# A change to a kernel

A Trainium2 kernel in raw Bass. Each change is traced through the code before it is run; then its result is given, and at the end why.

## The inputs

The reference program's inputs, by name, type and shape:

~~~text
x: float32 [8, 100, 256]
ctx_2048: float32 [8, 1444, 256]
mask_1xSxS2_ff0: float32 [1, 100, 1444]
g_xattn: float32 [2]
g_ffn: float32 [2]
L0_xattn_Wq: float32 [256, 2048]
L0_xattn_bq: float32 [2048]
L0_xattn_Wk: float32 [256, 512]
L0_xattn_bk: float32 [512]
L0_xattn_Wv: float32 [256, 512]
L0_xattn_bv: float32 [512]
L0_xattn_Wo: float32 [2048, 256]
L0_xattn_qn_w: float32 [128]
L0_xattn_kn_w: float32 [128]
L0_ffn_gate_weight: float32 [8, 256]
L0_ffn_wi: float32 [8, 256, 1024]
L0_ffn_wo: float32 [8, 1024, 256]
L1_xattn_Wq: float32 [256, 256]
L1_xattn_bq: float32 [256]
L1_xattn_Wkv: float32 [256, 512]
L1_xattn_bkv: float32 [512]
L1_xattn_Wp: float32 [256, 256]
L1_xattn_bp: float32 [256]
L1_ffn_Wr: float32 [8, 256]
L1_ffn_Wg: float32 [8, 176, 256]
L1_ffn_Wu: float32 [8, 176, 256]
L1_ffn_Wd: float32 [8, 256, 176]
L1_ffn_Wsg: float32 [352, 256]
L1_ffn_Wsu: float32 [352, 256]
L1_ffn_Wsd: float32 [256, 352]
~~~

## The kernel

This version passes the check below. Parts that the changes do not touch are left out, as marked.

~~~python
from contextlib import ExitStack
import numpy as np
import concourse.bass as bass
from concourse import mybir
F32 = mybir.dt.float32
BF16 = mybir.dt.bfloat16
I16 = mybir.dt.int16
I32 = mybir.dt.int32
ALU = mybir.AluOpType
ACT = mybir.ActivationFunctionType
AX = mybir.AxisListType
P = 128
BANK = 512
B = 8
S = 100
T = B * S
NT = -(-T // P)
TR = T - (NT - 1) * P
SE = 1444
D = 256
DC = D // P
# ... lines 22 to 25 left out
class Space:
# ... lines 27 to 33 left out
    def sb(self, name, shape, dt=F32):
        return self.ctx.enter_context(self.nc.sbuf_tensor(f"{self.stage}_{name}", shape, dt))
    def ps(self, name, shape, dt=F32):
        return self.ctx.enter_context(self.nc.psum_tensor(f"{self.stage}_{name}", shape, dt))
    def sem(self, name):
        self.sems.append(self.nc.alloc_semaphore(f"{self.stage}_{name}"))
        return self.sems[-1]
class Chain:
    def __init__(self, eng, sem, base=0):
        self.eng, self.sem, self.base, self.n = eng, sem, base, 0
# ... lines 44 to 47 left out
def wait_apart(eng, sem, value, passed):
    eng.wait_ge(sem, value)
    eng.sem_inc(passed, 1)
# ... lines 51 to 55 left out
        sp = Space(nc, ctx, "const")
# ... lines 57 to 65 left out
def layer_norm(nc, stage, ident, x_src, add_src, gate, x_dst, xnT, xrow=None):
    with ExitStack() as ctx:
        sp = Space(nc, ctx, stage)
# ... lines 69 to 71 left out
        add = sp.sb("add", [P, NT, D]) if add_src is not None else None
# ... lines 73 to 76 left out
        dve_own, sqrted, normed, turned, evac, stored, var_ready = (
# ... lines 78 to 138 left out
        def _(pe):
# ... lines 140 to 142 left out
            for j in range(4):
                c, n0 = j // 2, 4 * (j % 2)
                tiles = range(n0, min(n0 + 4, NT))
                for n in tiles:
                    rows = P if n < NT - 1 else TR
                    at = (n - n0) * P
# ... lines 149 to 151 left out
NH, NKV, HD = 16, 4, 128
# ... lines 153 to 155 left out
def attention0(nc, ident, xnT, ctxT, mask, Wq, bq, Wk, bk, Wv, bv, Wo, qn_w, kn_w, out):
# ... lines 157 to 165 left out
    with ExitStack() as ctx:
        sp = Space(nc, ctx, "a0")
# ... lines 168 to 178 left out
        cx = sp.sb("ctx", [P, DC, SE])
# ... lines 180 to 191 left out
        psum = sp.ps("banks", [P, 8, BANK])
        flat = psum[:, :, :].rearrange("p b n -> p (b n)")
        bank = [psum[:, i, :] for i in range(8)]
# ... lines 195 to 208 left out
        passed = sp.sem("passed")
        after = [[(False, c - 2)] if c >= 2 else [] for c in range(KC + 2)]
# ... lines 211 to 254 left out
        def _(pe):
            pe.wait_ge(wq_in, 16)
            with pe.Fori(0, B) as b:
# ... lines 258 to 277 left out
                def transpose(unit):
# ... lines 279 to 282 left out
                    to = bank[6 + i % 2]
# ... lines 284 to 294 left out
                def scores(h, n):
                    if n == 0 and h >= 2:
                        pe.wait_ge(max_done, NH * b + h - 1)
                    at, w = parts[n]
# ... lines 299 to 324 left out
                def turn(h, g):
# ... lines 326 to 328 left out
                    last = [u for u in range(unit) if turn_bank(u) == turn_bank(unit)]
# ... lines 330 to 333 left out
                    to = bank[turn_bank(unit)]
# ... lines 335 to 380 left out
        def _(dve):
# ... lines 382 to 386 left out
            with dve.Fori(0, B) as b:
# ... lines 388 to 393 left out
                for c in range(KC + 2):
                    if c >= 2:
                        at = (slice(0, rows_of(c - 2)), slice((c - 2) * NKV, (c - 1) * NKV))
# ... lines 397 to 405 left out
                    if 1 <= c <= KC:
                        at = (slice(0, rows_of(c - 1)), slice((c - 1) * NKV, c * NKV))
# ... lines 408 to 429 left out
                def maximum(h):
# ... lines 431 to 433 left out
                    dve.tensor_tensor_reduce(prob[:, h % 2, :], score_of[h % 2], maskt[:, :], 1.0, -HUGE,
                                             ALU.add, ALU.max, soft[:, 0, h:h + 1]).then_inc(max_found, 1)
                    dve.wait_ge(max_found, NH * b + h + 1)
                    dve.tensor_scalar(soft[:, 1, h:h + 1], soft[:, 0, h:h + 1], -1.0, None,
                                      ALU.mult).then_inc(max_done, 1)
# ... lines 439 to 441 left out
                for h in range(NH):
                    dve.wait_ge(pt_ready, NG * NH * b + NG * h + 2)
                    dve.wait_ge(pv_done, NG * NH * b + max(NG * (h - 1) + 2, 0))
                    dve.tensor_copy(PT[:, 1, :], bank[turn_bank(NG * h + 1)][:, 0:TG * S]).then_inc(pt_evac_dve, 1)
                    dve.wait_ge(exp_done, NH * b + h + 1)
# ... lines 447 to 449 left out
                    dve.tensor_scalar(orow[:, h, :], BO[0:S, 0:HD], soft[:, 3, h:h + 1], None,
                                      ALU.mult).then_inc(o_evac, 1)
# ... lines 452 to 454 left out
                dve.wait_ge(stored, 16 * b)
                dve.tensor_copy(ores[:, :], bank[4][0:S, 0:D]).then_inc(wo_evac, 1)
        @block.scalar
        def _(act):
            act.wait_ge(set_up, 1)
            with act.Fori(0, B) as b:
# ... lines 461 to 466 left out
                for c in range(len(after)):
# ... lines 468 to 478 left out
                    if 1 <= c <= KC:
                        at = (slice(0, rows_of(c - 1)), slice((c - 1) * NKV, c * NKV))
                        act.wait_ge(k_var, KC * b + c)
                        act.activation(kstat[at[0], 2, at[1]], kstat[at[0], 1, at[1]], ACT.Sqrt).then_inc(k_sd, 1)
# ... lines 483 to 494 left out
                def exponential(h):
                    act.wait_ge(max_done, NH * b + h + 1)
                    act.activation(prob[:, h % 2, :], prob[:, h % 2, :], ACT.Exp, bias=soft[:, 1, h:h + 1],
                                   accum_out=soft[:, 2, h:h + 1]).then_inc(exp_done, 1)
                exponential(0)
                for h in range(NH):
                    for g in (0, 2):
# ... lines 502 to 504 left out
                        if g < NG - 1:
                            act.copy(PT[:, g, :], of[:, 0:TG * S]).then_inc(pt_evac_act, 1)
                            if h + 1 < NH:
                                exponential(h + 1)
                        else:
                            act.copy(PT[:, g, 0:(TG - 1) * S], of[:, 0:(TG - 1) * S])
                            act.copy(PT[0:KR, g, (TG - 1) * S:], of[0:KR, (TG - 1) * S:TG * S]).then_inc(pt_evac_act, 1)
                for n in range(4):
                    act.wait_ge(ot_ready, 4 * b + n + 1)
                    act.copy(QO[:, 4 * n:4 * n + 4, :].rearrange("p h s -> p (h s)"),
                             bank[n][:, 0:4 * S]).then_inc(ot_evac, 1)
# ... lines 516 to 518 left out
def route(own, pe_logits, exped, logits, gate, small, top, E, index_weight):
# ... lines 520 to 528 left out
    dve.nop().then_inc(exped[0], 1)
# ... lines 530 to 542 left out
def moe0(nc, ident, ones, xnT, xrow, gateT, wi, wo, out):
# ... lines 544 to 546 left out
    with ExitStack() as ctx:
        sp = Space(nc, ctx, "m0")
        gw = sp.sb("gw", [P, DC, E0])
        before = sp.sb("before", [P, P])
# ... lines 551 to 563 left out
        psum = sp.ps("banks", [P, 8, BANK])
        bank = [psum[:, i, :] for i in range(8)]
# ... lines 566 to 568 left out
        (set_up, loaded, logits_ready, to_exp, exp_done, own_, masked, ranked, spread, xd_ready, xd_evac,
         dt_ready, dt_evac, h_ready, gelu_done, e_ready, e_evac, ans_ready, ans_evac, stored,
         pool_own) = (sp.sem(n) for n in names)
        w_in = [sp.sem(f"w_in{j}") for j in range(NS)]
# ... lines 573 to 576 left out
        def _(pool):
            pool.memset(before[:, :], 1.0).then_inc(pool_own, 1)
# ... lines 579 to 582 left out
            pool.wait_ge(pool_own, 1)
# ... lines 584 to 586 left out
        def _(sync):
# ... lines 588 to 597 left out
            sync.dma_start(full, ans[:, 0:NT - 1, :]).then_inc(stored, 16)
            sync.dma_start(rest, ans[0:TR, NT - 1, :]).then_inc(stored, 16)
            sync.wait_ge(stored, 32)
        @block.vector
        def _(dve):
# ... lines 603 to 607 left out
            dve.nop().then_inc(masked, 1)
# ... lines 609 to 620 left out
            for n in range(NT):
                dve.tensor_tensor(disp[:, n, :, :], slot_is[:, n, :].unsqueeze(1).to_broadcast([P, E0, CAP]),
                                  kept[:, n, :].unsqueeze(2).to_broadcast([P, E0, CAP]),
                                  ALU.mult).then_inc(spread, 1)
            for j in range(4):
                k, half = j // 2, j % 2
                dve.wait_ge(xd_ready, j + 1)
                dve.tensor_copy(xd[:, k, 4 * half:4 * half + 4, :].rearrange("p e c -> p (e c)"),
                                bank[2 + j][:, 0:W4]).then_inc(xd_evac, 1)
            for e in range(E0):
                for half in range(2):
                    w = min(4, NT - 4 * half)
                    cols = min(w * P, T - 4 * P * half)
                    dve.wait_ge(dt_ready, 2 * e + half + 1)
                    dve.tensor_copy(dispT[:, e, 4 * P * half:4 * P * half + cols],
                                    bank[6 + half][0:CAP, 0:cols]).then_inc(dt_evac, 1)
            with dve.Fori(0, E0 // 2) as i:
                for j in range(2):
                    dve.wait_ge(e_ready, NS + 2 * i + j + 1)
                    dve.tensor_copy(eo[:, bass.ds(2 * i + j, 1), :].rearrange("p a d -> p (a d)"),
                                    bank[4 + j][0:CAP, 0:D]).then_inc(e_evac, 1)
            for n in range(NT):
                dve.wait_ge(ans_ready, n + 1)
                dve.tensor_scalar(ans[:, n, :], bank[n % 2][:, 0:D], small[:, 4, n:n + 1], None,
                                  ALU.mult).then_inc(ans_evac, 1)
        @block.scalar
        def _(act):
            act.wait_ge(to_exp, 1)
            act.activation(gate[:, 2], gate[:, 2], ACT.Exp).then_inc(exp_done, 1)
            with act.Fori(0, E0 // 2) as i:
                for j in range(2):
                    if j == 0:
                        act.wait_ge(e_ready, NS + 2 * i)
                    for half in range(2):
                        act.wait_ge(h_ready, 4 * i + 2 * j + half + 1)
                        act.activation(hid[:, j, 4 * half:4 * half + 4, :].rearrange("p c s -> p (c s)"),
                                       bank[half + 2 * j][:, 0:W4], ACT.Gelu).then_inc(gelu_done, 1)
        @block.tensor
        def _(pe):
            pe.nop().then_inc(e_ready, NS)
# ... lines 661 to 728 left out
def moe1(nc, xnT, WrT, Wgu, Wd, out):
    FN = F1 // FC1
    with ExitStack() as ctx:
        sp = Space(nc, ctx, "m1")
# ... lines 733 to 743 left out
        psum = sp.ps("banks", [P, 8, BANK])
        bank = [psum[:, i, :] for i in range(8)]
        names = ("set_up", "loaded", "logits_ready", "to_exp", "exp_done", "own", "w_in0", "w_in1", "g_ready", "u_ready",
                 "silu_done", "gu_done", "o_ready", "o_done", "wcol_in", "stored", "weighted")
        (set_up, loaded, logits_ready, to_exp, exp_done, own_, w_in0, w_in1, g_ready, u_ready, silu_done, gu_done,
         o_ready, o_done, wcol_in, stored, weighted) = (sp.sem(n) for n in names)
# ... lines 750 to 761 left out
        def _(sync):
# ... lines 763 to 770 left out
            sync.dma_start(full, acc[:, 0:NT - 1, :]).then_inc(stored, 16)
            sync.dma_start(rest, acc[0:TR, NT - 1, :]).then_inc(stored, 16)
            sync.wait_ge(stored, 32)
        @block.scalar
        def _(act):
            act.wait_ge(to_exp, 1)
            act.activation(gate[:, 2], gate[:, 2], ACT.Exp).then_inc(exp_done, 1)
            with act.Fori(0, NX1 // 2) as i:
                for j in range(2):
                    for q in range(NQ):
# ... lines 781 to 786 left out
                        act.activation(silu[:, q % 2, :], bank[q % 2][0:FC1, 0:TH], ACT.Silu).then_inc(silu_done, 1)
        @block.vector
        def _(dve):
# ... lines 790 to 794 left out
            dve.tensor_tensor(weight[:, :, 0:E1], prob_, masks[0], ALU.mult).then_inc(weighted, 1)
            dve.wait_ge(weighted, 1)
            with dve.Fori(0, NX1 // 2) as i:
# ... lines 798 to 800 left out
                for j in range(2):
                    for q in range(NQ):
# ... lines 803 to 808 left out
                        dve.tensor_tensor(gu[:, c, half * TH:(half + 1) * TH], silu[:, q % 2, :],
                                          bank[2 + q % 2][0:FC1, 0:TH], ALU.mult).then_inc(gu_done, 1)
                    if j == 0:
                        dve.wait_ge(wcol_in, i + 1)
                    for n in range(NT):
# ... lines 814 to 817 left out
                        dve.scalar_tensor_tensor(out=acc[0:rows, n, :], in0=bank[4 + n % 4][0:rows, 0:D],
                                                 scalar=wcol[0:rows, j, n:n + 1], in1=acc[0:rows, n, :],
                                                 op0=ALU.mult, op1=ALU.add).then_inc(o_done, 1)
        @block.tensor
        def _(pe):
            pe.nop().then_inc(o_ready, NT)
# ... lines 824 to 831 left out
            with pe.Fori(0, NX1 // 2) as i:
                for j in range(2):
# ... lines 834 to 846 left out
                    for n in range(NT):
                        rows = P if n < NT - 1 else TR
                        pe.wait_ge(o_done, 2 * NT * i + max(NT * j + n - 3, 0))
                        for c in range(FN):
                            mm = pe.matmul(bank[4 + n % 4][0:rows, 0:D], gu[:, c, n * P:n * P + rows],
                                           wd[:, j, c, :], start=(c == 0), stop=(c == FN - 1))
# ... lines 853 to 874 stand in the diff
        w = sp.sb("w", [P, DC, 2 * C])
        bias = sp.sb("bias", [P, 2 * C])
# ... lines 877 to 883 stand in the diff
        ksplit = sp.sb("ksplit", [P, 2, 2, H1, 2, HD1], F16)
        kT = sp.sb("kT", [P, 2, 4, BANK], F16)
        vabs = sp.sb("vabs", [P, NR, C])
        vmax = sp.sb("vmax", [P, C])
        vcol = sp.sb("vcol", [P, DC, 3])
# ... lines 889 to 894 left out
        xps = sp.ps("xp", [P, 2, BANK])
        names = ("w_in", "cx_used", "kv_ready", "k_evac", "v_evac", "v_added", "own", "khat_done", "hi_done", "split",
                 "turned", "t_evac", "vm_ready", "vt_ready", "vd_done", "vs_ready", "stored", "id_done", "v_done", "sv_done")
        (w_in, cx_used, kv_ready, k_evac, v_evac, v_added, own_, khat_done, hi_done, split, turned, t_evac, vm_ready, vt_ready,
         vd_done, vs_ready, stored, id_done, v_done, sv_done) = (sp.sem(n) for n in names)
        passed = sp.sem("passed")
# ... lines 901 to 911 stand in the diff
            sync.dma_start(bias[:, :], bkv.to_broadcast([P, 2 * C])).then_inc(w_in, 16)
            def load(r, m):
                sync.wait_ge(cx_used, NM * r + m + 1)
                at = m * BANK
                sync.dma_start(cx[:, :, at:at + width[m]],
                               ctxT[:, :, bass.ds(r * RK + at, width[m])].rearrange("c p n -> p c n")
                               ).then_inc(cx_in[m], 16)
            def store(r, m):
                sync.wait_ge(t_evac, NPAIR * r + 2 * (m + 1))
                for i in range(4):
                    dst = k_dram.rearrange("(q i) (g r) n -> i g r q n", i=4, g=NR)
                    dst = dst[i, bass.ds(r, 1), :, :, m * BANK:m * BANK + width[m]].rearrange("a r q n -> (a r) q n")
                    sync.dma_start(dst, kT[32 * i:32 * i + 32, m % 2, :, 0:width[m]]).then_inc(stored_k[m % 2], 16)
            for m in range(NM):
                load(0, m)
            with sync.Fori(0, NR - 1) as r:
                for m in range(NM):
                    store(r, m)
                    load(r + 1, m)
            for m in range(NM):
                store(NR - 1, m)
            sync.wait_ge(sv_done, 1)
            sync.dma_start(sv_dram.rearrange("(c p) a -> p c a", p=P), vcol[:, :, 1:2],
                           allow_slow_non_contiguous=True).then_inc(stored, 16)
            for j in range(NR):
# ... lines 937 to 956 stand in the diff
                    i = pool.tensor_tensor(ksplit[0:n, u % 2, c, :, 1, :], kh[:, c], ksplit[0:n, u % 2, c, :, 0, :],
                                           ALU.subtract)
# ... lines 959 to 965 stand in the diff
                                       bias[0:n, C:2 * C].unsqueeze(1).to_broadcast([n, count, C]),
                                       ALU.add).then_inc(v_added, 1)
                    if u:
                        lower(r, u - 1)
                lower(r, NPAIR - 1)
        @block.tensor
        def _(pe):
            pe.nop().then_inc(cx_used, NM)
            pe.wait_ge(w_in, 32)
# ... lines 975 to 981 stand in the diff
                        for q in range(4):
                            mm = pe.transpose(tps[:, u % 2, c, q, 0:n],
                                              ksplit[0:n, u % 2, c, 4 * q:4 * q + 4].rearrange("p h s d -> p (h s d)"),
# ... lines 985 to 1000 stand in the diff
                        pe.nop().then_inc(cx_used, 1)
                    if u >= 2:
                        turn(u - 2)
                turn(NPAIR - 2)
                turn(NPAIR - 1)
# ... lines 1006 to 1009 left out
            pe.wait_ge(vd_done, 1)
            for k in range(DC):
                mm = pe.matmul(xps[:, 1, k * P:(k + 1) * P], ones[:, :], vdiag[:, k, :], start=True, stop=True)
            mm.then_inc(vs_ready, 1)
# ... lines 1014 to 1030 stand in the diff
                    act.wait_ge(khat_done, NPAIR * r + u + 1)
                    act.wait_ge(turned, NPAIR * r + max(u - 1, 0))
                    act.copy(ksplit[0:n, u % 2, 0:count, :, 0, :].rearrange("p c h d -> p (c h) d"),
                             khat[0:n, u % 2, 0:count * C].rearrange("p (g d) -> p g d", d=HD1)).then_inc(hi_done, 1)
                    if u >= 2:
                        out_of_psum(r, u - 2)
                out_of_psum(r, NPAIR - 2)
                out_of_psum(r, NPAIR - 1)
        @block.vector
        def _(dve):
            dve.wait_ge(w_in, 32)
            OWN = 5
            def magnitudes(j):
                dve.wait_ge(v_added, NPAIR * (j + 1))
                dve.tensor_reduce(vabs[:, j, :], vrow[:, j * CH:(j + 1) * CH, :].rearrange("p c d -> p d c"), AX.X,
                                  ALU.max, apply_absolute_value=True).then_inc(abs_done, 1)
# ... lines 1047 to 1053 stand in the diff
                    dve.wait_ge(kv_ready, NPAIR * r + u + 1)
                    i = dve.tensor_tensor(k_.rearrange("p (c n) -> p c n", c=count), kps[0:n, b, 0:count, :],
                                          bias[0:n, 0:C].unsqueeze(1).to_broadcast([n, count, C]), ALU.add)
                    i.then_inc(k_evac, 1)
                    dve.wait_ge(k_evac, NPAIR * r + u + 1)
                    own(dve.tensor_reduce(st[:, 0, 0:H], by_head(k_), AX.X, ALU.max, apply_absolute_value=True))
                    own(dve.tensor_scalar(st[:, 1, 0:H], st[:, 0, 0:H], 1.0 / 127.0, 1e-8, ALU.mult, ALU.max))
                    own(dve.reciprocal(st[:, 2, 0:H], st[:, 1, 0:H]))
                    own(dve.tensor_tensor(by_head(k_), by_head(k_),
                                          st[:, 2, 0:H].unsqueeze(2).to_broadcast([n, H, HD1]), ALU.mult))
                    own(dve.tensor_scalar(k_, k_, ROUND, ROUND, ALU.add, ALU.subtract))
                    dve.wait_ge(split, NPAIR * r + max(u - 1, 0))
                    dve.tensor_tensor(by_head(kh), by_head(k_),
                                      st[:, 1, 0:H].unsqueeze(2).to_broadcast([n, H, HD1]),
                                      ALU.mult).then_inc(khat_done, 1)
# ... lines 1069 to 1076 left out
            dve.wait_ge(abs_done, NR)
# ... lines 1078 to 1081 left out
            own(dve.tensor_scalar(vcol[:, :, 1], vcol[:, :, 0], 1.0 / 127.0, 1e-8, ALU.mult, ALU.max))
            dve.nop().then_inc(sv_done, 1)
            own(dve.reciprocal(vcol[:, :, 2], vcol[:, :, 1]))
            for k in range(DC):
                i = dve.tensor_scalar(vdiag[:, k, :], ident[:, :], vcol[:, k, 2:3], None, ALU.mult)
                own(i)
            dve.nop().then_inc(vd_done, 1)
            dve.wait_ge(vs_ready, 1)
            own(dve.tensor_copy(vsc[:, :], xps[:, 1, 0:C]))
# ... lines 1091 to 1096 stand in the diff
    C = H1 * HD1
    scale = float(HD1) ** -0.5
    with ExitStack() as ctx:
        sp = Space(nc, ctx, "q1")
        w = sp.sb("w", [P, DC, C])
        bias = sp.sb("bias", [P, C])
        q = sp.sb("q", [P, NT, C])
        st = sp.sb("st", [P, 4, NT, H1])
        nsq_t = sp.sb("nsq_t", [P, H1, QT1])
        qrep = sp.sb("qrep", [P, NT, H1, 2, HD1], F16)
        qT = sp.sb("qT", [P, 2, T], F16)
        id16 = sp.sb("id16", [P, P], F16)
        psum = sp.ps("qp", [P, 4, BANK])
        tps = [sp.ps(f"tp{i}", [P, T], F16) for i in range(2)]
        names = ("w_in", "q_ready", "own", "rep", "turned", "t_evac", "stored", "id_done", "nsq")
        (w_in, q_ready, own_, rep, turned, t_evac, stored, id_done, nsq) = (
            sp.sem(n) for n in names)
        stored_q = [sp.sem(f"stored_q{i}") for i in range(2)]
# ... lines 1115 to 1117 left out
        def _(sync):
# ... lines 1119 to 1121 left out
            sync.dma_start(nsq_dram, nsq_t[:, :, :].rearrange("p h n -> p (h n)")).then_inc(stored, 16)
            sync.dma_start(nsql_dram, st[0:TR, 3, NT - 1, :]).then_inc(stored, 16)
# ... lines 1124 to 1127 left out
            sync.wait_ge(stored, 32)
            for i in range(2):
                sync.wait_ge(stored_q[i], 16 * H1 // 8)
# ... lines 1131 to 1155 left out
        def _(act):
            for q4 in range(H1 // 4):
# ... lines 1158 to 1160 left out
                act.copy(qT[:, q4 % 2, :], tps[q4 % 2][:, :]).then_inc(t_evac, 1)
        @block.vector
        def _(dve):
# ... lines 1164 to 1177 left out
            own(dve.tensor_scalar(st[:, 3], st[:, 1], -1.0, None, ALU.mult))
            dve.tensor_copy(nsq_t[:, :, :].rearrange("p h n -> p n h"), st[:, 3, 0:QT1]).then_inc(nsq, 1)
            own(dve.tensor_tensor(qh, qh, st[:, 2].unsqueeze(3).to_broadcast([P, NT, H1, HD1]), ALU.mult))
            own(dve.tensor_scalar(q[:, :, :], q[:, :, :], ROUND, ROUND, ALU.add, ALU.subtract))
            for n in range(NT):
                i = dve.tensor_copy(qrep[:, n], qh[:, n].unsqueeze(2).to_broadcast([P, H1, 2, HD1]))
                own(i)
            dve.nop().then_inc(rep, 1)
            dve.nop().then_inc(own_, 1)
# ... lines 1187 to 1193 stand in the diff
    blocks = [(m, g) for m in range(NM) for g in range(NR)]
    assert len(blocks) == 24 and NTILE % 20 == 0
    with ExitStack() as ctx:
        sp = Space(nc, ctx, "a1")
        kb = sp.sb("kb", [P, 2, RK], F16)
        vb = sp.sb("vb", [P, 2, NR * CH, HD1], BF16)
        qb = sp.sb("qb", [P, 2, NR, T], F16)
        kl = sp.sb("kl", [P, 2, 4, RK], F16)
        vl = sp.sb("vl", [P, 2, 4, NR * CH, HD1], BF16)
        ql = sp.sb("ql", [P, NR, H1, TR], F16)
# ... lines 1204 to 1212 stand in the diff
        osc = sp.sb("osc", [P, 2, 2])
        ao = sp.sb("ao", [P, NT, C])
        aoT = sp.sb("aoT", [P, DC, T])
        wp = sp.sb("wp", [P, DC, D])
        bpb = sp.sb("bpb", [P, D])
        res = sp.sb("res", [P, NT, D])
        psum = sp.ps("banks", [P, 8, BANK])
        OB = 7
        names = ("w_in", "kv_in0", "kv_in1", "kl_in0", "kl_in1", "a_ready", "a_done", "max_found", "osc_done",
                 "sq_done", "pool_own", "b_ready", "exp_done", "bias_done",
                 "conv_done", "pv_part", "o_evac", "set_up", "aot_ready", "aot_evac",
                 "res_ready", "res_done", "stored")
        (w_in, kv_in0, kv_in1, kl_in0, kl_in1, a_ready, a_done, max_found, osc_done, sq_done, pool_own,
         b_ready, exp_done, bias_done, conv_done, pv_part, o_evac, set_up, aot_ready, aot_evac, res_ready, res_done, stored) = (
             sp.sem(n) for n in names)
        passed, q_cleared = sp.sem("passed"), sp.sem("q_cleared")
        N_WEIGHTS, N_HEAD = 8 + NR, 16 * (2 + NR)
        kv_in, kl_in = (kv_in0, kv_in1), (kl_in0, kl_in1)
        pt_in = [sp.sem(f"pt_in{m}") for m in range(NM // 2)]
# ... lines 1232 to 1242 left out
        def _(sync):
            sync.dma_start(nsq[:, 0:NMAIN], nsq_dram).then_inc(w_in, 16)
# ... lines 1245 to 1250 left out
            for g in range(NR):
                r = slice(32 * g, 32 * g + 32)
                sync.dma_start(ql[r, g], q_dram[:, :, QT1 * P:T].rearrange("h p t -> p h t")).then_inc(w_in, 16)
            sync.dma_start(wp[:, :, :], Wp.rearrange("(c p) n -> p c n", p=P)).then_inc(w_in, 16)
            sync.dma_start(bpb[:, :], bp.to_broadcast([P, D])).then_inc(w_in, 16)
            def head(h, par):
                sync.dma_start(kb[:, par, :], k_dram[h]).then_inc(kv_in[par], 16)
                for g in range(NR):
                    r = slice(32 * g, 32 * g + 32)
                    sync.dma_start(qb[r, par, g, :], q_dram[h]).then_inc(kv_in[par], 16)
                sync.dma_start(vb[:, par].rearrange("p c d -> p (c d)"),
                               v_dram[h].rearrange("p c d -> p (c d)")).then_inc(kv_in[par], 16)
            def left_keys(lt):
                sync.dma_start(kl[:, lt % 2], k_dram[4 * lt:4 * lt + 4].rearrange("h p n -> p h n")
                               ).then_inc(kl_in[lt % 2], 16)
# ... lines 1266 to 1283 stand in the diff
                            head(hp * 2 + 2, 0)
            sync.wait_ge(set_up, 1)
            head(0, 0)
            for lt in range(2):
                left_keys(lt)
                left_values(lt)
            with sync.Fori(0, H1 // 2 - 1) as hp:
# ... lines 1291 to 1297 stand in the diff
                    left_values(lt + 1)
            full, rest = token_tiles(out)
            sync.wait_ge(res_done, NT)
            sync.dma_start(full, res[:, 0:NT - 1, :]).then_inc(stored, 16)
            sync.dma_start(rest, res[0:TR, NT - 1, :]).then_inc(stored, 16)
            sync.wait_ge(stored, 32)
        @block.gpsimd
        def _(pool):
# ... lines 1306 to 1331 stand in the diff
            act.wait_ge(sq_done, 1)
            UNROLL = 20
            with act.Fori(0, NTILE // UNROLL) as i:
                for j in range(UNROLL):
                    tile = UNROLL * i + j
                    act.wait_ge(bias_done, tile + 1)
                    act.wait_ge(o_evac, tile)
                    for n in range(NU):
# ... lines 1340 to 1348 stand in the diff
        def _(dve):
            dve.nop().then_inc(o_evac, 3)
            dve.wait_ge(w_in, 16 * N_WEIGHTS)
            dve.tensor_scalar(sq[:, :], nsq[:, :], -1.0, None, ALU.mult).then_inc(sq_done, 1)
            def tile_col(tile):
                return slice(tile, tile + 1) if isinstance(tile, int) else bass.ds(tile, 1)
            def largest(tile, j, early=False):
                if not early:
                    dve.wait_ge(exp_done, NU * tile - 10)
                dve.wait_ge(a_done, NX * (tile + 1))
                dve.tensor_reduce(nb[:, j % 2, 0:1], mx[:, j % 2, :], AX.X, ALU.max).then_inc(max_found, 1)
            def bias(tile, j):
                dve.wait_ge(max_found, tile + 1)
                dve.tensor_scalar(nb[:, j % 2, 1:2], nb[:, j % 2, 0:1], nsq[:, tile_col(tile)], LN255,
                                  ALU.mult, ALU.add).then_inc(bias_done, 1)
            def sum_up(tile, slot):
                dve.wait_ge(exp_done, NU * tile + NU + 2)
                dve.tensor_reduce(osc[:, slot % 2, 0:1], sums[:, slot % 4, :], AX.X, ALU.add).then_inc(osc_done, 1)
# ... lines 1367 to 1369 left out
            def outputs(tile, slot, places):
                dve.wait_ge(pv_part, NU * (tile + 2))
# ... lines 1372 to 1392 left out
            def head_places(h, qt):
                at = slice(h * HD1, (h + 1) * HD1) if isinstance(h, int) else bass.ds(h * HD1, HD1)
                return [(slice(0, P), slice(0, HD1), ao[:, qt, at], svb[:, at])]
            def left_places(lt):
                out_ = []
                for i in range(4):
                    at = slice((4 * lt + i) * HD1, (4 * lt + i + 1) * HD1)
# ... lines 1400 to 1419 left out
            for j in range(4):
# ... lines 1421 to 1423 left out
                dve.tensor_copy(aoT[:, c, n0 * P:n0 * P + w], psum[:, j, 0:w]).then_inc(aot_evac, 1)
            for n in range(NT):
                rows = P if n < NT - 1 else TR
                dve.wait_ge(res_ready, n + 1)
                dve.tensor_tensor(res[0:rows, n, :], psum[0:rows, 4 + n % 3, 0:D], bpb[0:rows, :],
                                  ALU.add).then_inc(res_done, 1)
        @block.tensor
        def _(pe):
# ... lines 1432 to 1437 left out
            def b_unit(ops, n, tile):
                pe.wait_ge(exp_done, NU * tile + n + 1)
                m = n // 2
                for g in (2 * (n % 2), 2 * (n % 2) + 1):
                    for lhsT, rhs, rows in ops(m, g):
                        mm = pe.matmul(psum[rows, 3 + g, 0:width[m]], lhsT, rhs, start=True, stop=True)
                mm.then_inc(b_ready, 1)
            def pv_piece(values, cols, k, tile):
# ... lines 1446 to 1461 stand in the diff
                a = [(nxt, k, tile + 1) for k in range(done, len(blocks))] if nxt is not None else []
                a += [(later, k, tile + 2) for k in range(AHEAD)] if later is not None else []
                for n in range(NU):
                    if cur is not None:
                        b_unit(cur[0], n, tile)
                    for ops, k, t in a[len(a) * n // NU:len(a) * (n + 1) // NU]:
# ... lines 1468 to 1470 left out
            def pair(hp, last):
                for par in range(2):
                    for qt in range(QT1):
                        tile = hp * (2 * QT1) + par * QT1 + qt
                        prev = main_tile(par, qt - 1) if qt else main_tile(1 - par, QT1 - 1)
                        if qt == QT1 - 2:
                            if par == 0:
                                pe.wait_ge(kv_in[1], N_HEAD * (hp + 1))
                            elif not last:
                                pe.wait_ge(kv_in[0], N_HEAD * (hp + 2))
# ... lines 1481 to 1502 left out
            for lt in range(NLEFT):
                if 1 <= lt < NLEFT - 1:
                    pe.wait_ge(kl_in[(lt + 1) % 2], 48)
                if lt >= 3:
                    pe.wait_ge(kl_in[(lt - 1) % 2], 64)
# ... lines 1508 to 1513 left out
            for j in range(4):
                c, n0 = j // 2, 4 * (j % 2)
                for n in range(n0, min(n0 + 4, NT)):
                    rows = P if n < NT - 1 else TR
                    at = (n - n0) * P
# ... lines 1519 to 1540 left out
        sp = Space(nc, ctx, "all")
# ... lines 1542 to 1588 left out
~~~

## The check

Each version is built for the chip and then run in the instruction-level simulator with its race detector on. The run must end, and the outputs must be finite and agree with the reference within bounds. A version can fail by a data race, a semaphore race, a deadlock, NaN or inf, wrong values, a read of memory that it has not written, or a refusal by the build. The simulator fills memory that was never written with NaN and refuses most reads of bytes that still belong to an earlier tile.

## Change 1, to the kernel above

~~~diff
--- before.py
+++ after.py
@@ -853,22 +853,25 @@
                         mm.then_inc(o_ready, 1)
 H1, HD1 = 16, 16
 F16 = mybir.dt.float16
+U8 = mybir.dt.uint8
 NR = 4
 RK = B * SE // NR
-CH = -(-RK // P)
-CR = RK - (CH - 1) * P
+CH = 2 * -(-RK // (2 * P))
+CR = (RK - (CH - 2) * P) // 2
 NM = -(-RK // BANK)
 LW = RK - (NM - 1) * BANK
-LCH = -(-LW // P)
 LN255 = float(np.log(255.0))
 QT1 = T // P
 NMAIN = H1 * QT1
 NLEFT = H1 // 4
 NTILE = NMAIN + NLEFT
 def kv1(nc, ident, ones, ctxT, Wkv, bkv, k_dram, v_dram, sv_dram):
-    NPAIR = (CH + 1) // 2
-    assert CH % 2 == 1 and NPAIR == 2 * NM
-    shape_of = lambda u: (P, 2) if u < NPAIR - 1 else (CR, 1)
+    NPAIR = CH // 2
+    assert NPAIR == 2 * NM
+    rows_in = lambda u: P if u < NPAIR - 1 else CR
+    def keys_of(u, c):
+        at = 2 * u * P
+        return slice(at + c * P, at + (c + 1) * P) if u < NPAIR - 1 else slice(at + c, RK, 2)
     C = H1 * HD1
     with ExitStack() as ctx:
         sp = Space(nc, ctx, "kv")
@@ -877,7 +880,7 @@
         cx = sp.sb("ctx", [P, DC, RK])
         vrow = sp.sb("vrow", [P, NR * CH, C])
         vraw = sp.sb("vraw", [P, 2, 2, C])
-        vint = sp.sb("vint", [P, H1, NR * CH, HD1], BF16)
+        vint = sp.sb("vint", [P, 2, H1, CH, HD1], BF16)
         kb = sp.sb("kb", [P, 2, 2 * C])
         kst = sp.sb("kst", [P, 2, 3, 2 * H1])
         khat = sp.sb("khat", [P, 2, 2 * C])
@@ -901,11 +904,12 @@
         abs_done = sp.sem("abs_done")
         cx_in = [sp.sem(f"cx_in{m}") for m in range(NM)]
         stored_k = [sp.sem(f"stored_k{i}") for i in range(2)]
+        stored_v = [sp.sem(f"stored_v{i}") for i in range(2)]
         block = ctx.enter_context(nc.Block())
         width = [BANK] * (NM - 1) + [LW]
         def values_of(j):
             at = slice(j * CH, (j + 1) * CH)
-            return vrow[:, at, :], vint[:, :, at, :].rearrange("p h c d -> p c h d")
+            return vrow[:, at, :], vint[:, j % 2].rearrange("p h c d -> p c h d")
         @block.sync
         def _(sync):
             sync.dma_start(w[:, :, :], Wkv.rearrange("(c p) n -> p c n", p=P)).then_inc(w_in, 16)
@@ -937,20 +941,22 @@
                 sync.wait_ge(v_done, j + 1)
                 at = slice(j * CH, (j + 1) * CH)
                 sync.dma_start(v_dram[:, :, at, :].rearrange("h p c d -> p h (c d)"),
-                               vint[:, :, at, :].rearrange("p h c d -> p h (c d)")).then_inc(stored, 16)
-            sync.wait_ge(stored, 16 * (NR + 1))
+                               vint[:, j % 2].rearrange("p h c d -> p h (c d)")).then_inc(stored_v[j % 2], 16)
+            sync.wait_ge(stored, 16)
+            for i in range(2):
+                sync.wait_ge(stored_v[i], 16 * NR // 2)
             for i in range(2):
                 sync.wait_ge(stored_k[i], 16 * 4 * NR * NM // 2)
         @block.gpsimd
         def _(pool):
             pool.tensor_copy(id16[:, :], ident[:, :]).then_inc(id_done, 1)
             for r in range(NR):
-                i = pool.memset(vrow[:, (r + 1) * CH - 1, :], 0.0)
+                i = pool.memset(vrow[:, (r + 1) * CH - 2:(r + 1) * CH, :], 0.0)
             i.then_inc(id_done, 1)
             pool.wait_ge(w_in, 32)
             pool.wait_ge(id_done, 2)
             def lower(r, u):
-                n, count = shape_of(u)
+                n, count = rows_in(u), 2
                 kh = khat[0:n, u % 2, 0:count * C].rearrange("p (c h d) -> p c h d", c=count, h=H1)
                 pool.wait_ge(hi_done, NPAIR * r + u + 1)
                 for c in range(count):
@@ -959,7 +965,7 @@
                 i.then_inc(split, 1)
             with pool.Fori(0, NR) as r:
                 for u in range(NPAIR):
-                    n, count = shape_of(u)
+                    n, count = rows_in(u), 2
                     v = vrow[0:n, bass.ds(r * CH + 2 * u, count), :]
                     wait_apart(pool, v_evac, NPAIR * r + u + 1, passed)
                     pool.tensor_tensor(v, vraw[0:n, u % 2, 0:count, :],
@@ -975,7 +981,7 @@
             pe.wait_ge(id_done, 2)
             with pe.Fori(0, NR) as r:
                 def turn(u):
-                    n, count = shape_of(u)
+                    n, count = rows_in(u), 2
                     wait_apart(pe, split, NPAIR * r + u + 1, passed)
                     wait_apart(pe, t_evac, NPAIR * r + max(u - 1, 0), passed)
                     for c in range(count):
@@ -985,16 +991,15 @@
                                               id16[0:n, 0:n])
                     mm.then_inc(turned, 1)
                 for u in range(NPAIR):
-                    n, count = shape_of(u)
+                    n, count = rows_in(u), 2
                     if u % 2 == 0:
                         pe.wait_ge(cx_in[u // 2], 16 * (r + 1))
                     pe.wait_ge(k_evac, NPAIR * r + max(u - 1, 0))
                     pe.wait_ge(v_evac, NPAIR * r + max(u - 1, 0))
                     for c in range(count):
-                        at = (2 * u + c) * P
                         for bank, cols in ((kps, slice(0, C)), (vps, slice(C, 2 * C))):
                             for k in range(DC):
-                                mm = pe.matmul(bank[0:n, u % 2, c, :], cx[:, k, at:at + n], w[:, k, cols],
+                                mm = pe.matmul(bank[0:n, u % 2, c, :], cx[:, k, keys_of(u, c)], w[:, k, cols],
                                                start=(k == 0), stop=(k == DC - 1))
                     mm.then_inc(kv_ready, 1)
                     if u % 2 == 1:
@@ -1014,17 +1019,17 @@
         @block.scalar
         def _(act):
             def out_of_psum(r, u):
-                n, count = shape_of(u)
+                n, count = rows_in(u), 2
                 m = u // 2
                 if u % 2 == 0:
                     act.wait_ge(stored_k[m % 2], 16 * 4 * (NM // 2 * r + m // 2))
                 act.wait_ge(turned, NPAIR * r + u + 1)
                 at = (u % 2) * 2 * P
-                act.copy(kT[:, m % 2, :, at:at + count * n].rearrange("p q (c n) -> p c q n", c=count),
+                act.copy(kT[:, m % 2, :, at:at + count * n].rearrange("p q (n c) -> p c q n", c=count),
                          tps[:, u % 2, 0:count, :, 0:n]).then_inc(t_evac, 1)
             with act.Fori(0, NR) as r:
                 for u in range(NPAIR):
-                    n, count = shape_of(u)
+                    n, count = rows_in(u), 2
                     act.wait_ge(kv_ready, NPAIR * r + u + 1)
                     act.wait_ge(v_added, NPAIR * r + max(u - 1, 0))
                     act.copy(vraw[0:n, u % 2, 0:count, :], vps[0:n, u % 2, 0:count, :]).then_inc(v_evac, 1)
@@ -1047,7 +1052,7 @@
             def key_range(r, last=False):
                 own = Chain(dve, own_, (OWN * NPAIR) * r)
                 for u in range(NPAIR):
-                    n, count = shape_of(u)
+                    n, count = rows_in(u), 2
                     b, H = u % 2, count * H1
                     k_, st, kh = kb[0:n, b, 0:count * C], kst[0:n, b], khat[0:n, b, 0:count * C]
                     by_head = lambda ap: ap.rearrange("p (h d) -> p h d", d=HD1)
@@ -1091,6 +1096,8 @@
             for j in range(NR):
                 v, to = values_of(j)
                 own(dve.tensor_tensor(v, v, vsc[:, :].unsqueeze(1).to_broadcast([P, CH, C]), ALU.mult))
+                if j >= 2:
+                    dve.wait_ge(stored_v[j % 2], 16 * (j // 2))
                 dve.tensor_scalar(to, v.rearrange("p c (h d) -> p c h d", h=H1), ROUND, ROUND, ALU.add,
                                   ALU.subtract).then_inc(v_done, 1)
 def q1(nc, ident, xnT, Wq, bq, q_dram, nsq_dram, nsql_dram):
@@ -1187,7 +1194,6 @@
 def attention1(nc, ident, q_dram, nsq_dram, nsql_dram, k_dram, v_dram, sv_dram, Wp, bp, out):
     C = H1 * HD1
     width = [BANK] * (NM - 1) + [LW]
-    NPL = 3
     AHEAD = 6
     NU = 2 * NM
     NX = NM * NR
@@ -1204,9 +1210,9 @@
         nsq = sp.sb("nsq", [P, NTILE])
         sq = sp.sb("sq", [P, NTILE])
         svb = sp.sb("svb", [P, C])
-        pi = sp.sb("pi", [P, NPL, NR, BANK], I16)
-        pb = sp.sb("pb", [P, NM // 2, 2, NR * BANK], BF16)
-        pt = sp.sb("pt", [P, NM, NR * 4, P], BF16)
+        pi = sp.sb("pi", [P, 2, NM // 2, 2, NR, BANK], U8)
+        pp = sp.sb("pp", [P, NM, 2 * NR, P], BF16)
+        pt = sp.sb("pt", [P, NM, 2 * NR, 2, P], BF16)
         mx = sp.sb("mx", [P, 2, NX])
         nb = sp.sb("nb", [P, 2, 2])
         sums = sp.sb("sums", [P, 4, NU])
@@ -1266,18 +1272,20 @@
             def left_values(lt):
                 sync.dma_start(vl[:, lt % 2].rearrange("p h c d -> p h (c d)"),
                                v_dram[4 * lt:4 * lt + 4].rearrange("h p c d -> p h (c d)")).then_inc(kl_in[lt % 2], 16)
-            def turns(tile):
+            def turns(tile, odd):
                 for m in range(0, NM, 2):
-                    wait_apart(sync, conv_done, NPL + NM * tile + m + 2, passed)
-                    wait_apart(sync, pv_part, NU * tile + 2 * m + 4, passed)
-                    chunks = 2 * NR * BANK // P if m < NM - 2 else NR * (BANK // P + LCH)
+                    wait_apart(sync, exp_done, NU * tile + 2 * m + 6, passed)
+                    wait_apart(sync, conv_done, NM * tile + m + 2, passed)
                     sync.dma_start_transpose(
-                        pt[:, m:m + 2].rearrange("p m c q -> p (m c) q")[:, 0:chunks],
-                        pb[:, m // 2].rearrange("p m n -> p (m n)")[:, 0:chunks * P]).then_inc(pt_in[m // 2], 16)
+                        pp[:, m:m + 2].rearrange("p m c q -> p (m c) q"),
+                        pi[:, odd, m // 2].rearrange("p m g n -> p (m g n)").bitcast(BF16)
+                        ).then_inc(pt_in[m // 2], 16)
             def pair(hp, last):
                 for par in range(2):
                     for qt in range(QT1):
-                        turns(hp * (2 * QT1) + par * QT1 + qt)
+                        turns(hp * (2 * QT1) + par * QT1 + qt, qt % 2)
+                        if qt == 0 and not (par == 1 and last):
+                            wait_apart(sync, pv_part, NU * (hp * (2 * QT1) + par * QT1 + 1), passed)
                         if qt == 0 and par == 0:
                             head(hp * 2 + 1, 1)
                         if qt == 0 and par == 1 and not last:
@@ -1291,7 +1299,8 @@
                 pair(hp, False)
             pair(H1 // 2 - 1, True)
             for lt in range(NLEFT):
-                turns(NMAIN + lt)
+                turns(NMAIN + lt, lt % 2)
+                wait_apart(sync, pv_part, NU * (NMAIN + lt + 1), passed)
                 if lt + 2 < NLEFT:
                     left_keys(lt + 2)
                 if 1 <= lt < NLEFT - 1:
@@ -1306,26 +1315,23 @@
             pool.memset(qb[:, :, :, :], 0.0).then_inc(q_cleared, 1)
             pool.memset(ql[:, :, :, :], 0.0).then_inc(q_cleared, 1)
             pool.memset(vb[:, 1], 0.0).then_inc(set_up, 1)
-            for m in range(0, NM, 2):
-                pool.memset(pt[:, m:m + 2], 0.0).then_inc(pt_in[m // 2], 16)
-            pool.memset(pb[:, NM // 2 - 1, 1, :], 0.0).then_inc(pool_own, 1)
-            pool.wait_ge(pool_own, 1)
-            pool.nop().then_inc(conv_done, NPL)
+            pool.memset(pt[:, :, :, :, :], 0.0).then_inc(pool_own, 1)
+            for odd in range(2):
+                pool.memset(pi[:, odd, NM // 2 - 1, 1, :, :], 0).then_inc(pool_own, 1)
+            pool.wait_ge(pool_own, 3)
+            for m in range(NM // 2):
+                pool.nop().then_inc(pt_in[m], 32)
+            pool.nop().then_inc(conv_done, NM)
             with pool.Fori(0, NTILE // 2) as i:
                 for j in range(2):
                     tile = 2 * i + j
                     for m in range(NM):
-                        wait_apart(pool, exp_done, 2 + NU * tile + 2 * m + 2, passed)
                         if m % 2 == 0:
-                            wait_apart(pool, pt_in[m // 2], 16 * (tile + 1), passed)
-                        to = pb[:, m // 2, m % 2, :]
-                        if m < NM - 1:
-                            pool.tensor_scalar(to, pi[:, m % NPL].rearrange("p g n -> p (g n)"), 1.0, 0.0,
-                                               ALU.mult, ALU.add).then_inc(conv_done, 1)
-                        else:
-                            to = to[:, 0:NR * LCH * P].rearrange("p (g n) -> p g n", g=NR)
-                            pool.tensor_scalar(to[:, :, 0:LW], pi[:, m % NPL, :, 0:LW], 1.0, 0.0,
-                                               ALU.mult, ALU.add).then_inc(conv_done, 1)
+                            wait_apart(pool, pt_in[m // 2], 16 * (tile + 3), passed)
+                        wait_apart(pool, pv_part, NU * tile + 2 * m + 2, passed)
+                        pool.tensor_scalar(pt[:, m, :, :, :],
+                                           pp[:, m, :, :].bitcast(U8).rearrange("p c (q s) -> p c s q", s=2), 1.0, 0.0,
+                                           ALU.mult, ALU.add).then_inc(conv_done, 1)
         @block.scalar
         def _(act):
             act.nop().then_inc(exp_done, 2)
@@ -1340,9 +1346,9 @@
                         m, g = n // 2, 2 * (n % 2)
                         w = width[m]
                         wait_apart(act, b_ready, NU * tile + n + 1, passed)
-                        if n % 2 == 0:
-                            wait_apart(act, conv_done, NM * tile + m + 1, passed)
-                        act.activation(pi[:, m % NPL, g:g + 2, 0:w], psum[:, 3 + g:5 + g, 0:w], ACT.Exp,
+                        if n % 4 == 0:
+                            wait_apart(act, pt_in[m // 2], 16 * (tile + 1), passed)
+                        act.activation(pi[:, j % 2, m // 2, m % 2, g:g + 2, 0:w], psum[:, 3 + g:5 + g, 0:w], ACT.Exp,
                                        bias=nb[:, j % 2, 1:2], scale=sq[:, bass.ds(tile, 1)],
                                        accum_out=sums[:, j % 4, n:n + 1]).then_inc(exp_done, 1)
         @block.vector
@@ -1446,16 +1452,15 @@
                 m = k // 2
                 if k == 0:
                     pe.wait_ge(o_evac, tile + 2)
-                if k % 4 == 0:
-                    pe.wait_ge(pt_in[m // 2], 16 * (tile + 1))
-                n_ch = 4 if m < NM - 1 else LCH
+                if k % 2 == 0:
+                    pe.wait_ge(conv_done, NM * tile + m + 1)
                 for g in (2 * (k % 2), 2 * (k % 2) + 1):
-                    for j in range(n_ch):
+                    for j in range(4):
                         c = 4 * m + j
-                        rows = P if c < CH - 1 else CR
-                        mm = pe.matmul(psum[:, OB, 0:cols], pt[0:rows, m, n_ch * g + j, :],
+                        rows = P if c < CH - 2 else CR
+                        mm = pe.matmul(psum[:, OB, 0:cols], pt[0:rows, m, 2 * g + j // 2, j % 2, :],
                                        values(g * CH + c)[0:rows], start=(k == 0 and g == 0 and j == 0),
-                                       stop=(k == NU - 1 and g == NR - 1 and j == n_ch - 1))
+                                       stop=(k == NU - 1 and g == NR - 1 and j == 3))
                 mm.then_inc(pv_part, 1)
             pieces = [[k for k in range(NU) if 2 + k * 10 // 12 == n] for n in range(NU)]
             def body(tile, cur, nxt, later, prev, prev_cols=HD1, done=AHEAD):
~~~

### Trace

1. The diff in order, without judgement.
- Constants: `CH` becomes 2*ceil(2888/256)=24 (was 23), `CR` becomes (2888-22*128)/2=36 (was 72), `LCH` goes, `U8` is new. NM=6, LW=328, NTILE=100.
- kv1: `NPAIR`=12, `rows_in`, and `keys_of` with a stepped slice for the last pair.
- `vint` becomes two slots, with the new semaphores `stored_v[0..1]`.
- gpsimd memsets two chunks of `vrow` per range. `kT` columns are interleaved "(n c)".
- attention1: `pi` is U8 with two tile slots, `pb` goes, `pp` (BF16) and a reshaped `pt` come in.
- sync `turns`: waits `exp_done` and `conv_done`, and transposes `pi` into `pp`. `pv_part` waits move next to the head loads.
- gpsimd: new memsets, initial counts 32 and 6, and conversion from `pp` to `pt`.
- ACT: waits `pt_in` instead of `conv_done`. PE: waits `conv_done` instead of `pt_in`.

2. Does the key split cover every key? For u<11, `slice(at + c * P, at + (c + 1) * P)` gives 128 keys each. For u=11, at=2816: c=0 takes 2816,2818..2886 and c=1 takes 2817..2887, 36 each. Together 2816+72=2888. Both operands of the last unit lie in `cx` bank 5 (2560..2887), covered by `cx_in[5]`. `pe.matmul(bank[0:n, u % 2, c, :], cx[:, k, keys_of(u, c)], ...)` has a free step of 2, which stays inside the partition.

3. Do K columns and V rows agree? `kT[..., at:at + count*n].rearrange("p q (n c) -> p c q n")` puts chunk c, row n at column at+2n+c. For u=11, at=256 and the columns end at 256+71=327 < 328. V keeps row n in chunk 2u+c. So an adjacent column pair (2n, 2n+1) belongs to row n of chunks 2u and 2u+1.

4. Does the byte transpose produce that row? `pi[:, odd, m // 2]` is 2*4*512=4096 bytes, hence 2048 two-byte elements, 16 blocks of 128. The block index is (m%2)*8+2g+half, matching `pp[:, m:m+2]` with 8 blocks per m. Element n of a block lands on partition n, holding bytes s=0,1. The rearrange "p c (q s) -> p c s q" gives `pt[n, m, 2g+half, s, q]`. PE reads `pt[0:rows, m, 2 * g + j // 2, j % 2, :]` with c=4m+j. At m=5, j=2,3: c=22,23, rows=36. The mapping agrees with step 3.

5. Unwritten bytes. Bank m=5 gets only 328 columns from ACT, yet the DMA reads 512. `pool.memset(pi[:, odd, NM // 2 - 1, 1, :, :], 0)` fills both slots; ACT reaches that pair only after `wait_apart(act, pt_in[m // 2], ...)`, whose first 32 comes after `pool.wait_ge(pool_own, 3)`. That also orders memset against ACT's writes. `pt` is memset in the same way. `pp` is read only after a DMA. `vrow` chunks 22 and 23 are zeroed, so rows 36..127 are defined for `magnitudes`.

6. `pi` reuse. `pt_in` is 32+16(t+1) after tile t. ACT at tile 0 needs 16, tile 1 needs 32, both met by the nop; tile 2 needs 48, the DMA of tile 0; tile 99 needs 1600, the DMA of tile 97. The slot is `j % 2`, and tile=20i+j keeps parity. Sync's `qt % 2` and `lt % 2` match since 12hp+6par and 96 are even.

7. Can two DMAs share one `pt_in[m]` in flight, the hazard the Trainium skill's DMA page warns of? DMA of tile t waits `conv_done >= 6t+m+2`, which with the initial 6 means conversions m and m+1 of tile t-1 finished. Those waited `pt_in >= 16(t+2)`, the full count of tile t-1. So one at a time, and `pp` is free when overwritten.

8. RAW into the DMA: `exp_done >= 12t+2m+6`, initial 2, so exps 0..2m+3 of the tile are done: for m=4 all 12. Complete.

9. `pt` order. `pv_piece` in body(tile) serves tile-1: the old wait 16*(tile+1) with an initial 16 says so. The new wait `NM * tile + m + 1` equals 6+6(tile-1)+m+1, the conversion just needed. At tile 0 the nop's 6 suffices and `pt` is zero. Conversion (t,m) waits `pv_part >= 12t+2m+2`; after the round on zeros, pieces 0..2m+1 of the preceding round have read `pt[m]`. The printed `outputs` wait `NU * (tile + 2)` is consistent with that base.

10. Deadlock? body(t) needs conversions of t-1, which need the DMA of t-1, exps of t-1 and pieces run in body(t-1). ACT at t needs DMA t-2. Sync's `pv_part >= 12(tile+1)` after `turns(tile)` is body(tile)'s pieces, which need nothing later from sync. The last left wait is 1200 at tile 99, also body(99). Every edge points backwards.

11. The removed `pv_part` wait protected `vb`, `kb` and `vl`. The old last value in `turns` was 12tile+12; the new wait has that same value, placed before `head(...)`. At par=1, last, no load follows, so the skip is harmless. For `left_values(lt + 1)`, pieces of lt-1 are in body(lt), covered.

12. `vint` slots: DVE at j=2,3 waits 16 on `stored_v[0]`, `stored_v[1]`, each with one DMA so far. The final wait is 16*4//2=32, two stores each. `stored` now counts just the 16 of `sv_dram`.

13. Space: `pi`+`pb`+`pt` was 12288+24576+24576=61440; new is 24576+12288+24576=61440. `vb` adds 256 and `vl` 1024. In kv1 `vint` falls from 47104 to 24576 while `vrow` adds 4096. The growth is small.

14. Legality and values. The transpose is 2-byte, 128 partitions, SBUF destination, from SP, as the Trainium skill's DMA page requires. gpsimd touches SBUF only. 255 fits U8, and accum sums stay fp32. Could byte pairs such as 255,255 seen as BF16 be taken for NaN on the way? The transpose moves bytes and the conversion reads U8, so no arithmetic uses them. Whether the simulator objects to such patterns in a DMA, and whether `bitcast` accepts a size change, is not shown by the code; these are the remaining risks.

15. Weighing: no fault follows from the printed lines. The riskiest new access is ACT's rewrite of a `pi` slot, closed by `wait_apart(act, pt_in[m // 2], 16 * (tile + 1), passed)`; the `pp`/`pt` hand-offs are closed by `pt_in`, `conv_done` and `pv_part`. The forecast is a pass, with doubt left for NaN-like BF16 patterns.

Verdict before the run: it passes the check (chance of passing: 73 in 100).

### Result

The version produced NaN or inf.

~~~text
NonfiniteError: a1_pi has 1 nan elements, 0.0003814697265625%
~~~

## Trying a fix

Step 14 left this fault open: bytes of `pi` seen as BF16. The message's 1 element in 262144 is one transpose source, 128 partitions times 2048 two-byte elements. A high byte of 127 or 255 over a low byte above 128 is a BF16 NaN. `I16` has none.

~~~diff
--- before.py
+++ after.py
@@ -1212,5 +1212,5 @@
         svb = sp.sb("svb", [P, C])
         pi = sp.sb("pi", [P, 2, NM // 2, 2, NR, BANK], U8)
-        pp = sp.sb("pp", [P, NM, 2 * NR, P], BF16)
+        pp = sp.sb("pp", [P, NM, 2 * NR, P], I16)
         pt = sp.sb("pt", [P, NM, 2 * NR, 2, P], BF16)
         mx = sp.sb("mx", [P, 2, NX])
@@ -1279,5 +1279,5 @@
                     sync.dma_start_transpose(
                         pp[:, m:m + 2].rearrange("p m c q -> p (m c) q"),
-                        pi[:, odd, m // 2].rearrange("p m g n -> p (m g n)").bitcast(BF16)
+                        pi[:, odd, m // 2].rearrange("p m g n -> p (m g n)").bitcast(I16)
                         ).then_inc(pt_in[m // 2], 16)
             def pair(hp, last):
~~~

Source and destination of the transpose both become `I16`, still two bytes wide, so every byte pair is a finite integer and the `bitcast(U8)` of `pp` reads the same bytes. Space, counts and order stay the same. The new risk is a refusal: the Trainium skill's page on DMA lists bf16 and fp16 for the transpose. A race or wrong values in work after the first NaN could also have been hidden. Chance of passing: 77 in 100.

The patched version passed the check.

The run confirms that the simulator accepts an `I16` transpose and that the NaN was the only failure; the patched version was not run on a chip. The patch only quiets the check: the same bytes are moved and computed on as before. It gives up no overlap and no part of the change. Its two hunks were tested together, so neither is proven alone, and the printed lines show no further place to mend.

## Why change 1 failed

The rule comes from the message: the source of a DMA is tested in the dtype of its access, even where nothing computes on it. Before the change the transpose read `pb`, converted numbers from 0 to 255, each finite in BF16. On a chip (not run) the failing version likely gives the same bytes, since the Trainium skill's DMA page says that the X-bar reorders data; that page lists bf16 and fp16 for transposes, so the simulator's acceptance of `I16` settles nothing there.

The trace in hindsight. Step 14 was the one that went wrong. It named the pattern, "Could byte pairs such as 255,255 seen as BF16 be taken for NaN on the way?", and answered that "no arithmetic uses them", which helps only if arithmetic alone is checked. It left the simulator's part as a remaining risk, and step 15 carried that doubt into a pass.

The printed code allowed a better weighing. `.bitcast(BF16)` makes every pair of exp bytes a float operand of `sync.dma_start_transpose`, and the check's list of failures names "NaN or inf" apart from wrong values. Working out the encoding would have shown that the NaN patterns lie among ordinary byte values and are not confined to 255,255. Comparison with the old `pb`, a buffer of converted finite numbers, would have shown the change of meaning. That the simulator tests an operand that is only moved was not shown before the run.

To carry over. When a change packs raw bytes and moves them by DMA under a float dtype, work out whether ordinary byte values form NaN or inf in that dtype, since the simulator checks the source of a DMA as that float type even where nothing computes on it.
